# A change to a kernel

A Trainium2 kernel in raw Bass for eight cores. Each change is traced through the code before it is run; then its result is given, and at the end why.

## The inputs

From the reference program:

~~~python
kernel_name = 'mk_prb_d1_jaxref_r4_8de6b6'
~~~

The reference program's inputs, by name, type and shape, before any split over the cores:

~~~text
L0_attn_x: float32 [8, 1024, 256]
L0_attn_Wqkv_w: float32 [768, 256]
L0_attn_Wqkv_b: float32 [768]
L0_attn_gn_w: float32 [256]
L0_attn_gn_b: float32 [256]
L0_attn_out_w: float32 [256, 256]
L0_attn_out_b: float32 [256]
L0_ffn_mix_kernel: float32 [3, 256]
L0_ffn_W1: float32 [9, 256, 64]
L0_ffn_b1: float32 [9, 64]
L0_ffn_W2: float32 [9, 64, 256]
L0_ffn_b2: float32 [9, 256]
L0_ffn_Wo1: float32 [256, 64]
L0_ffn_bo1: float32 [64]
L0_ffn_Wo2: float32 [64, 9]
L0_ffn_bo2: float32 [9]
L0_ffn_gamma: float32 [256]
L0_ffn_beta: float32 [256]
~~~

## The kernel

This version passes the check below. Parts that the changes do not touch are left out, as marked.

~~~python
from contextlib import ExitStack
import concourse.bass as bass
from concourse import mybir
ALU = mybir.AluOpType
ACT = mybir.ActivationFunctionType
F32 = mybir.dt.float32
F32R = mybir.dt.float32r
BF16 = mybir.dt.bfloat16
AX_X = mybir.AxisListType.X
EPS = 1e-5
P = 128
GROUP = 4
GROUPS = 2
PAIRS = 4
TILES = 2 * PAIRS
# ... lines 16 to 18 left out
DH = 8
SPLIT_ROWS = 65
WARM = 13
def columns(E, NJ, D, DC):
    def places(parts):
        at, found = 0, {}
# ... lines 25 to 33 left out
def block_kernel(nc, x, early, late, w1, w2, attn_w, out):
    S, D = x.shape
    DC = D // P
    NJ = w2.shape[1]
    DM = NJ * P // 10
    E = NJ * P // DM - 1
# ... lines 40 to 51 left out
    with ctx:
        def sb(name, shape, dt=F32):
            return ctx.enter_context(nc.sbuf_tensor(name, shape, dt))
        def sem(name):
            return ctx.enter_context(nc.semaphore(name))
# ... lines 57 to 64 left out
        w2_last = sb("w2_last", [P, D], F32R)
        attn_w_sb = sb("attn_w_sb", [P, DC, 5 * D])
        wqkvT, wq, outwT = attn_w_sb[:, :, 0:3 * D], attn_w_sb[:, :, 3 * D:4 * D], attn_w_sb[:, :, 4 * D:5 * D]
# ... lines 68 to 74 stand in the diff
        warm_out = sb("warm_out", [P, 1])
        def part(tile, at, name):
            first, width = at[name]
            return tile[:, first:first + width]
        ident, bq_col, gnw_col, gnb_col, tap, b1_col, bo1_col = [
            part(early_sb, early_at, n) for n in ("ident", "bq", "gnw", "gnb", "tap", "b1", "bo1")]
        path_of, feature_rank, rank, part_rows, bo2, wo2, b2, rows, head_mask, head_mean, beta, out_b, gamma = [
            part(late_sb, late_at, n) for n in (
# ... lines 83 to 100 stand in the diff
        router_h = sb("router_h", [P, GROUPS, GT])
        score = sb("score", [P, GROUP, E])
        best = sb("best", [P, GROUP])
# ... lines 104 to 110 left out
        z_stats = sb("z_stats", [P, TILES, 6])
        z_mv = sb("z_mv", [P, TILES, 2])
        z_var = sb("z_var", [P, TILES])
# ... lines 114 to 128 stand in the diff
        ctx_mean, ctx_bias = ctx_cols[:, :, 0], ctx_cols[:, :, 1]
        head_avg = sb("head_avg", [P, DC])
        dev = sb("dev", [P, DC])
# ... lines 132 to 141 left out
        bank = [ctx.enter_context(nc.psum_tensor(f"ps_bank{i}", [P, 512], F32)) for i in range(8)]
        ps_t = [bank[0], bank[1]]
        ps_ffn = [bank[p % 2] for p in range(PAIRS)]
# ... lines 145 to 151 stand in the diff
        ps_value = bank[3]
        ps_bias = bank[3]
        ps_mask = bank[7]
        ps_h = [bank[i] for i in (5, 6, 0, 1, 5, 6, 5, 6, 5, 6)]
        ps_warm = bank[6]
        def before(n):
            return max((m for m in range(n) if ps_h[m] is ps_h[n]), default=None)
# ... lines 159 to 165 stand in the diff
         path_bias_ready, prep_ready) = [sem(n) for n in (
             "var_ready", "rstd_ready", "x_shift_ready", "xn_even_ready", "xn_odd_ready", "t_ready", "xnT_ready",
             "center_ready", "xm_ready", "xm_hi_ready", "xm_lo_ready", "w1_hi_ready", "w1_lo_ready",
             "w2_hi_ready", "w2_lo_ready", "w2_last_ready", "b1_ready", "bias_done", "path_bias_ready", "prep_ready")]
        (h_ready, router_ready, scores_done, choice_ready, route_done, chosen_ready, masked, hm_hi_ready,
         hm_lo_ready) = [sem(n) for n in (
             "h_ready", "router_ready", "scores_done", "choice_ready", "route_done", "chosen_ready", "masked",
             "hm_hi_ready", "hm_lo_ready")]
        (ffn_ready, z_ready, z_var_ready, z_rstd_ready, attn_ready, x_biased, combined, attn_copied, out_ready,
         late_out_ready, xnT_hi_ready,
# ... lines 176 to 189 stand in the diff
        POOL_LAST = 2
        def chunk(c):
            return slice(P * c, P * (c + 1))
        def pair(p):
            return slice(2 * p, 2 * p + 2)
        def halves(ps, n=512):
            return ps[:, 0:n].rearrange("p (c n) -> p c n", c=DC)
# ... lines 197 to 201 left out
        def _(sp):
            sp.dma_start(x_sb[:, pair(0), :], x_dram[0]).then_inc(x_in[0], 16)
            sp.dma_start(early_sb[:, :], early).then_inc(early_in, 16)
            for p in range(1, PAIRS):
                sp.dma_start(x_sb[:, pair(p), :], x_dram[p]).then_inc(x_in[p], 16)
# ... lines 207 to 210 left out
            for p in (0, 2, 1):
# ... lines 212 to 215 left out
                sp.dma_start(out_dram[p], out_sb[:, pair(p), :]).then_inc(stored, 16)
            for t in range(2):
                sp.wait_ge(late_out_ready, PAIRS - 1 - POOL_LAST + t + 1)
                sp.dma_start(out_dram[PAIRS - 1][:, t, :], out_sb[:, TILES - 2 + t, :]).then_inc(stored, 16)
            sp.wait_ge(stored, 16 * (PAIRS + 1))
        @block.gpsimd
        def _(pool):
            def x_pow(p):
                pool.wait_ge(var_ready, p + 1)
                nc.gpsimd.tensor_tensor(x_rstd[:, pair(p)], x_var[:, pair(p)], minus_half[:, :].to_broadcast([P, 2]),
                                        ALU.pow).then_inc(rstd_ready, 1)
            def w1_low(i):
                pool.wait_ge(w1_hi_ready, i + 1)
                cols = W1_PARTS[i]
                nc.gpsimd.tensor_tensor(w1_lo[:, :, cols], w1_sb[:, :, cols], w1_hi[:, :, cols].bitcast(F32),
                                        ALU.subtract).then_inc(w1_lo_ready, 1)
            def mixed_low(g, c):
                pool.wait_ge(xm_hi_ready, DC * g + c + 1)
                nc.gpsimd.tensor_tensor(xm_lo[:, g, c, :], xm[:, g, c, :], xm_hi[:, g, c, :].bitcast(F32),
                                        ALU.subtract).then_inc(xm_lo_ready, 1)
            def normalise_odd(p):
# ... lines 237 to 243 stand in the diff
                r = DM if j == LAST else P
                pool.wait_ge(hm_hi_ready, m + 1)
                nc.gpsimd.tensor_tensor(hm_lo[g][0:r, j, :], hm[0:r, m % SLOTS, :], hm_hi[g][0:r, j, :].bitcast(F32),
                                        ALU.subtract).then_inc(hm_lo_ready, 1)
            def w2_low():
                pool.wait_ge(w2_hi_ready, 1)
                nc.gpsimd.tensor_tensor(w2_lo[:, :, :], w2_sb[:, 0:LAST, :], w2_hi[:, 0:LAST, :].bitcast(F32),
                                        ALU.subtract).then_inc(w2_lo_ready, 1)
            def head_pow():
                pool.wait_ge(head_var_ready, 1)
                nc.gpsimd.tensor_tensor(head_rstd[:, :], head_var[:, :], minus_half[:, :].to_broadcast([P, DC]),
                                        ALU.pow).then_inc(head_rstd_ready, 1)
            def bias_x(p):
                pool.wait_ge(attn_row_ready, 1)
                nc.gpsimd.tensor_tensor(x_sb[:, pair(p), :], x_sb[:, pair(p), :],
                                        attn_row[:, :].rearrange("p (o n) -> p o n", o=1).to_broadcast([P, 2, D]),
                                        ALU.add).then_inc(x_biased, 1)
            def z_pow(p):
                pool.wait_ge(z_var_ready, p + 1)
                nc.gpsimd.tensor_tensor(z_rstd[:, pair(p)], z_var[:, pair(p)], minus_half[:, :].to_broadcast([P, 2]),
                                        ALU.pow).then_inc(z_rstd_ready, 1)
            def add_attention(p):
                pool.wait_ge(combined, p + 1)
                pool.wait_ge(attn_copied, p + 1)
                nc.gpsimd.tensor_tensor(out_sb[:, pair(p), :], x_sb[:, pair(p), :], attn_sb[:, p, :, :],
                                        ALU.add).then_inc(out_ready, 1)
            pool.wait_ge(half_made, 1)
# ... lines 271 to 301 left out
        def _(act):
            def w1_high(i):
# ... lines 304 to 306 left out
                nc.scalar.activation(w1_hi[:, :, cols], w1_sb[:, :, cols], ACT.Copy).then_inc(w1_hi_ready, 1)
            def w2_high():
                act.wait_ge(w2_in, 16)
                nc.scalar.activation(w2_hi[:, 0:LAST, :], w2_sb[:, 0:LAST, :], ACT.Copy)
                nc.scalar.activation(w2_hi[0:DM, LAST, :], w2_sb[0:DM, LAST, :], ACT.Copy)
                nc.scalar.activation(w2_last[:, :], w2_sb[:, LAST, :], ACT.Copy).then_inc(w2_hi_ready, 1)
            def transposed(p):
# ... lines 314 to 320 stand in the diff
                    nc.scalar.activation(xm[:, g, c, :], xnT[:, c, 1 + GT * g:1 + GT * (g + 1)], ACT.Copy,
                                         scale=tap[:, 1, c:c + 1]).then_inc(center_ready, 1)
            def mixed_high(g, c):
                act.wait_ge(xm_ready, DC * g + c + 1)
                nc.scalar.activation(xm_hi[:, g, c, :], xm[:, g, c, :], ACT.Copy).then_inc(xm_hi_ready, 1)
# ... lines 326 to 329 left out
            def choices(g):
                act.wait_ge(route_done, g + 1)
                nc.scalar.activation(chosen[:, g, :], ps_mask[:, :], ACT.Copy).then_inc(chosen_ready, 1)
            def hidden_high(m):
# ... lines 334 to 336 left out
                if j == LAST:
                    nc.scalar.activation(hm_lo[g][DM:P, j, :], hm[0:DM, m % SLOTS, :], ACT.Copy)
                nc.scalar.activation(hm_hi[g][0:r, j, :], hm[0:r, m % SLOTS, :], ACT.Copy).then_inc(hm_hi_ready, 1)
            def attention_high(g):
                act.wait_ge(xnT_ready, DC * 2 * (g + 1))
                nc.scalar.activation(xnT_hi[:, :, GT * g:GT * (g + 1)], xnT[:, :, 1 + GT * g:1 + GT * (g + 1)],
                                     ACT.Copy).then_inc(xnT_hi_ready, 1)
# ... lines 344 to 353 stand in the diff
            def copy_attention(p):
                act.wait_ge(attn_ready, p + 1)
                nc.scalar.activation(attn_sb[:, p, :, :], halves(ps_attn[p]), ACT.Copy).then_inc(attn_copied, 1)
            act.wait_ge(half_made, 1)
# ... lines 358 to 367 left out
            mixed_high(0, 1)
            center(1)
            w1_high(2)
# ... lines 371 to 389 stand in the diff
            attention_high(1)
            hidden_high(6)
            hidden_high(7)
            hidden_high(8)
            hidden_high(9)
            read(ps_chain, attn_hi[:, :, :], map_out_done, attn_hi_ready)
# ... lines 396 to 398 left out
        def _(dve):
# ... lines 400 to 404 left out
            def link(ins):
                dve.wait_ge(dve_done, done(ins))
            def x_statistics(p):
                dve.wait_ge(x_in[p], 16)
                for t in (2 * p, 2 * p + 1):
                    last = nc.vector.bn_stats(x_stats[:, t, :], x_sb[:, t, :])
                return done(last)
            def x_variance(p, after):
                dve.wait_ge(dve_done, after)
                dve.nop(nofuse=True)
                for t in (2 * p, 2 * p + 1):
                    last = nc.vector.bn_aggr(x_mv[:, t, :], x_stats[:, t, :])
                link(last)
                nc.vector.tensor_scalar(x_var[:, pair(p)], x_mv[:, pair(p), 1], EPS, None, ALU.add)\
                    .then_inc(var_ready, 1)
            def x_offset(p):
                dve.wait_ge(rstd_ready, p + 1)
                nc.vector.scalar_tensor_tensor(x_shift[:, pair(p)], x_mv[:, pair(p), 0], -1.0, x_rstd[:, pair(p)],
                                               ALU.mult, ALU.mult).then_inc(x_shift_ready, 1)
            def normalise_even(p):
# ... lines 425 to 431 stand in the diff
                for c in range(DC):
                    dve.wait_ge(center_ready, DC * g + c + 1)
                    left.append(done(nc.vector.scalar_tensor_tensor(
                        xm[:, g, c, :], xnT[:, c, GT * g:GT * (g + 1)], tap[:, 0, c:c + 1], xm[:, g, c, :],
                        ALU.mult, ALU.add)))
                dve.wait_ge(xnT_ready, DC * min(2 * g + 3, PAIRS))
                for c in range(DC):
                    dve.wait_ge(dve_done, left[c])
                    nc.vector.scalar_tensor_tensor(xm[:, g, c, :], xnT[:, c, 2 + GT * g:2 + GT * (g + 1)],
                                                   tap[:, 2, c:c + 1], xm[:, g, c, :],
                                                   ALU.mult, ALU.add).then_inc(xm_ready, 1)
            def bias_blocks():
# ... lines 444 to 454 stand in the diff
                hi, lo = slice(DM, RK), slice(RL, RL + E)
                for r in (hi, lo):
                    last = nc.vector.tensor_tensor(path_bias[r, :], ps_bias[r, 0:D], b2[r, :], ALU.add)
                link(last)
                for r in (hi, lo):
                    last = nc.vector.tensor_copy(w2_hi[r, LAST, :], path_bias[r, :])
                link(last)
                nc.vector.tensor_tensor(w2_hi[lo, LAST, :], path_bias[lo, :], w2_hi[lo, LAST, :].bitcast(F32),
                                        ALU.subtract).then_inc(path_bias_ready, 1)
            def w2_last_low():
                dve.wait_ge(w2_hi_ready, 1)
                nc.vector.tensor_tensor(w2_last[DM:P, :], w2_sb[DM:P, LAST, :], w2_last[DM:P, :].bitcast(F32),
                                        ALU.subtract).then_inc(w2_last_ready, 1)
            def choose(g):
                dve.wait_ge(scores_done, g + 1)
                link(nc.vector.tensor_tensor(score[:, :, :], ps_mask[:, 0:GROUP * E].rearrange("p (t e) -> p t e", e=E),
                                             bo2.rearrange("p (o e) -> p o e", o=1).to_broadcast([P, GROUP, E]),
                                             ALU.add))
                link(nc.vector.tensor_reduce(best[:, :], score[:, :, :], AX_X, ALU.max))
# ... lines 474 to 476 left out
                link(nc.vector.tensor_tensor(tied[:, :, :], tied[:, :, :],
                                             rank.rearrange("p (o e) -> p o e", o=1).to_broadcast([P, GROUP, E]),
                                             ALU.mult))
                nc.vector.tensor_reduce(choice[:, g, :], tied[:, :, :], AX_X, ALU.max).then_inc(choice_ready, 1)
# ... lines 481 to 484 left out
            def mask(m):
# ... lines 486 to 491 left out
                nc.vector.scalar_tensor_tensor(hm[0:r, m % SLOTS, :], chosen[0:r, g, :], feature_rank[0:r, j:j + 1],
                                               ps_h[n][0:r, :], ALU.is_equal, ALU.mult).then_inc(masked, 1)
            def attention_low(g):
                dve.wait_ge(xnT_hi_ready, g + 1)
                nc.vector.tensor_tensor(xnT_lo[:, :, GT * g:GT * (g + 1)], xnT[:, :, 1 + GT * g:1 + GT * (g + 1)],
# ... lines 497 to 531 stand in the diff
                nc.vector.tensor_copy(ctx_cols[:, :, :], ps_small[:, DC:3 * DC].rearrange("p (c n) -> p c n", n=2))\
                    .then_inc(means_ready, 1)
# ... lines 534 to 541 stand in the diff
                dve.wait_ge(avg_done, 1)
                nc.vector.tensor_copy(head_avg[:, :], ps_small[:, 3 * DC:4 * DC])
                link(nc.vector.tensor_tensor(dev[:, :], ctx_mean, ps_small[:, 3 * DC:4 * DC], ALU.subtract))
                return done(nc.vector.tensor_tensor(dev[:, :], dev[:, :], dev[:, :], ALU.mult))
            def feature_spread(after):
                dve.wait_ge(dve_done, after)
                nc.vector.scalar_tensor_tensor(second[:, :], square_sum[:, :], 1.0 / S, dev[:, :], ALU.mult,
                                               ALU.add).then_inc(second_ready, 1)
            def head_variance():
                dve.wait_ge(var_done, 1)
                nc.vector.tensor_scalar(head_var[:, :], ps_small[:, 4 * DC:5 * DC], EPS, None, ALU.add)\
                    .then_inc(head_var_ready, 1)
            def group_norm():
                dve.wait_ge(head_rstd_ready, 1)
                nc.vector.tensor_tensor(gn_shift[:, :], ctx_bias, head_avg[:, :], ALU.subtract)
                link(nc.vector.tensor_tensor(gn_scale[:, :], head_rstd[:, :], gnw_col, ALU.mult))
                dve.nop(nofuse=True)
                for c in range(DC):
                    last = nc.vector.tensor_scalar(outw_scaled[:, c, :], outwT[:, c, :], gn_scale[:, c:c + 1],
                                                   None, ALU.mult)
                last.then_inc(scaled_ready, 1)
                link(nc.vector.tensor_tensor(gn_shift[:, :], gn_shift[:, :], gn_scale[:, :], ALU.mult))
                nc.vector.tensor_tensor(gn_shift[:, :], gn_shift[:, :], gnb_col, ALU.add).then_inc(shift_ready, 1)
            def matrix_low():
                dve.wait_ge(attn_hi_ready, 1)
                nc.vector.tensor_tensor(attn_lo[:, :, :], halves(ps_chain), attn_hi[:, :, :].bitcast(F32),
                                        ALU.subtract).then_inc(attn_lo_ready, 1)
            def attention_row():
                dve.wait_ge(row_done, 1)
                nc.vector.tensor_tensor(attn_row[:, :], ps_row[:, 0:D], row_bias[:, :], ALU.add)\
                    .then_inc(attn_row_ready, 1)
            def z_rows(p):
# ... lines 574 to 580 stand in the diff
                    last = nc.vector.bn_stats(z_stats[:, 2 * p + t, :], z[:, p % 2, t, :])
                return done(last)
            def z_moments(p, after):
                dve.wait_ge(dve_done, after)
                dve.nop(nofuse=True)
                for t in range(2):
                    last = nc.vector.bn_aggr(z_mv[:, 2 * p + t, :], z_stats[:, 2 * p + t, :])
                link(last)
                nc.vector.tensor_scalar(z_var[:, pair(p)], z_mv[:, pair(p), 1], EPS, None, ALU.add)\
                    .then_inc(z_var_ready, 1)
                for t in range(2):
                    last = nc.vector.scalar_tensor_tensor(z[:, p % 2, t, :], z[:, p % 2, t, :],
                                                          z_mv[:, 2 * p + t, 0:1], gamma, ALU.subtract, ALU.mult)
                return done(last)
            def combine(p, after):
# ... lines 596 to 598 left out
                dve.nop(nofuse=True)
                for t in range(2 * p, 2 * p + 2):
                    last = nc.vector.scalar_tensor_tensor(x_sb[:, t, :], z[:, p % 2, t % 2, :], z_rstd[:, t:t + 1],
                                                          x_sb[:, t, :], ALU.mult, ALU.add)
                last.then_inc(combined, 1)
            def final(p, parts):
# ... lines 605 to 607 left out
                for t in range(0, 2, n):
                    tiles = slice(2 * p + t, 2 * p + t + n)
                    nc.vector.tensor_tensor(out_sb[:, tiles, :], halves(ps_attn[p])[:, t:t + n, :], x_sb[:, tiles, :],
# ... lines 611 to 616 stand in the diff
            after = [x_statistics(0)]
            x_variance(0, after[0])
# ... lines 619 to 630 left out
            dve.wait_ge(early_in, 16)
            nc.vector.tensor_copy(ident_bf[:, :], ident)
# ... lines 633 to 655 stand in the diff
            feature_means()
            mask(5)
# ... lines 658 to 683 left out
        def _(pe):
            mm = nc.tensor.matmul
            def split_mm(ps, parts, started=False, ended=True):
                todo = [(a, r) for lh, ll, rh, rl in parts for a, r in ((lh, rh), (lh, rl), (ll, rh))]
                for i, (a, r) in enumerate(todo):
                    last = mm(ps, a, r, start=(i == 0 and not started), stop=(i == len(todo) - 1 and ended))
                return last
            def square(ps, lhs, rhs):
                for m in range(DC):
                    for c in range(DC):
                        last = mm(ps[:, D * m:D * (m + 1)], lhs(c, m), rhs(c), start=(c == 0), stop=(c == DC - 1))
                return last
            def transposes(p):
                pe.wait_ge(xn_even_ready, p + 1)
                pe.wait_ge(xn_odd_ready, p + 1)
                if p >= 2:
                    pe.wait_ge(xnT_ready, DC * (p - 1))
                for c in range(DC):
                    for t in range(2):
                        last = nc.tensor.transpose(ps_t[p % 2][:, PT * c + P * t:PT * c + P * (t + 1)],
                                                   xn[:, 2 * p + t, chunk(c)], ident)
                last.then_inc(t_ready, 1)
# ... lines 706 to 712 stand in the diff
                        last = mm(ps_bias[at:at + E, 0:D], b1_blocks[0:r, j, :], w2_sb[0:r, j, :],
# ... lines 714 to 722 stand in the diff
                    pe.wait_ge(masked, MASKS.index(before(n)) + 1)
                elif n >= 2:
                    pe.wait_ge(xnT_ready, DC * PAIRS)
                for c in range(DC):
                    pe.wait_ge(xm_hi_ready, DC * g + c + 1)
                    mm(ps_h[n][:, :], w1_hi[:, c, chunk(j)], xm_hi[:, g, c, :], start=(c == 0), stop=False)
                    pe.wait_ge(w1_lo_ready, w1_part(j))
                    mm(ps_h[n][:, :], w1_lo[:, c, chunk(j)], xm_hi[:, g, c, :], start=False, stop=False)
            def hidden_end(n):
                g, j = ORDER[n]
                for c in range(DC):
                    pe.wait_ge(xm_lo_ready, DC * g + c + 1)
                    last = mm(ps_h[n][:, :], w1_hi[:, c, chunk(j)], xm_lo[:, g, c, :], start=False,
                              stop=(c == DC - 1))
                last.then_inc(h_ready, 1)
            def hidden(n):
                hidden_begin(n)
                hidden_end(n)
# ... lines 741 to 756 left out
            def ffn(p, t):
# ... lines 758 to 767 left out
                ps, hi, lo = ps_ffn[p][:, D * t:D * (t + 1)], hm_hi[g], hm_lo[g]
                split_mm(ps, [(hi[:, j, toks], lo[:, j, toks], w2_hi[:, j, :], w2_lo[:, j, :])
                              for j in range(LAST)], ended=False)
                mm(ps, hi[:, LAST, toks], w2_hi[:, LAST, :], start=False, stop=False)
                last = mm(ps, lo[:, LAST, toks], w2_last[:, :], start=False, stop=True)
                if t == 1:
                    last.then_inc(ffn_ready, 1)
            def attention(p):
# ... lines 776 to 782 left out
                for t in range(2):
                    toks = slice(P * (2 * p + t), P * (2 * p + t + 1))
                    last = split_mm(ps_attn[p][:, D * t:D * (t + 1)],
# ... lines 786 to 848 stand in the diff
                    last = mm(ps_small[:, DC + 2 * c:DC + 2 * (c + 1)], kv[:, c, :], q_cols[:, c, :], start=True,
# ... lines 850 to 858 stand in the diff
            def head_spread():
                pe.wait_ge(second_ready, 1)
# ... lines 861 to 866 stand in the diff
                pe.wait_ge(shift_ready, 1)
                for c in range(DC):
                    last = mm(ps_row[:, 0:D], gn_shift[:, c:c + 1].to_broadcast([P, P]), outwT[:, c, :],
                              start=(c == 0), stop=(c == DC - 1))
                last.then_inc(row_done, 1)
            pe.wait_ge(warm_made, 1)
            for _i in range(WARM):
                mm(ps_warm[:, :], warm[:, 0:P], warm[:, :], start=True, stop=True)
            pe.wait_ge(early_in, 16)
            transposes(0)
            gram_tile(0)
            transposes(1)
            gram_tile(1)
            gram_tile(2)
# ... lines 881 to 910 stand in the diff
            hidden(6)
            head_spread()
            hidden(7)
            ffn(0, 0)
            ffn(0, 1)
            hidden(8)
            hidden(9)
# ... lines 918 to 921 left out
            for p in range(2, PAIRS):
                ffn(p, 0)
                ffn(p, 1)
            for p in range(PAIRS):
                attention(p)
def kernel(**inputs):
# ... lines 928 to 932 left out
    B, S, D = a["attn_x"].shape
    E, DM = a["ffn_b1"].shape
    NJ = (E + 1) * DM // P
    LAST = NJ - 1
    DC = D // P
# ... lines 938 to 958 left out
    part_rows = np.zeros((P, 1), f)
# ... lines 960 to 971 left out
    late = packed(late_places, {
        "path_of": path_of.reshape(NJ, P, E).transpose(1, 0, 2).reshape(P, NJ * E),
        "feature_rank": as_cols(feature_rank), "rank": np.tile(np.arange(E, 0, -1, dtype=f), (P, 1)),
        "part_rows": part_rows, "bo2": np.tile(a["ffn_bo2"], (P, 1)), "wo2": at_rows(E, [(DM, a["ffn_Wo2"])]),
        "b2": at_rows(D, [(DM, a["ffn_b2"]), (DM + 32, a["ffn_b2"])]),
        "rows": np.tile(a["attn_Wqkv_b"][D:], (P, 1)), "head_mask": same_head, "head_mean": same_head / DH,
# ... lines 978 to 997 left out
~~~

## The check

Each version is built for the chip and then run in the instruction-level simulator with its race detector on. The run must end, and the outputs must be finite and agree with the reference within bounds. A version can fail by a data race, a semaphore race, a deadlock, NaN or inf, wrong values, a read of memory that it has not written, or a refusal by the build. The simulator fills memory that was never written with NaN and refuses most reads of bytes that still belong to an earlier tile.

## Change 1, to the kernel above

~~~diff
--- before.py
+++ after.py
@@ -68,7 +68,6 @@
         b1_blocks = sb("b1_blocks", [P, NJ, E])
         path_bias = sb("path_bias", [P, D])
         ident_bf = sb("ident_bf", [P, P], BF16)
-        bk_parts = sb("bk_parts", [SPLIT_ROWS, D], F32R)
         row_bias = sb("row_bias", [P, D])
         minus_half = sb("minus_half", [P, 1])
         warm = sb("warm", [P, 512], BF16)
@@ -83,18 +82,17 @@
                 "path_of", "feature_rank", "rank", "part_rows", "bo2", "wo2", "b2", "rows", "head_mask",
                 "head_mean", "beta", "out_b", "gamma")]
         tap = tap.rearrange("p (j c) -> p j c", c=DC)
-        bk_row, bv_row = rows[0:SPLIT_ROWS, 0:D], rows[0:SPLIT_ROWS, D:2 * D]
+        bk_rows, bv_rows = rows[:, 0:D], rows[:, D:2 * D]
         x_sb = sb("x_sb", [P, TILES, D])
         x_stats = sb("x_stats", [P, TILES, 6])
         x_mv = sb("x_mv", [P, TILES, 2])
         x_var = sb("x_var", [P, TILES])
         x_rstd = sb("x_rstd", [P, TILES])
         x_shift = sb("x_shift", [P, TILES])
-        xn = sb("xn", [P, TILES, D])
+        xn = sb("xn", [P, TILES, D + 1])
         xnT = sb("xnT", [P, DC, S + 2])
         xnT_hi = sb("xnT_hi", [P, DC, S], F32R)
         xnT_lo = sb("xnT_lo", [P, DC, S], F32R)
-        col_sum = sb("col_sum", [P, DC, PAIRS])
         xm = sb("xm", [P, GROUPS, DC, GT])
         xm_hi = sb("xm_hi", [P, GROUPS, DC, GT], F32R)
         xm_lo = sb("xm_lo", [P, GROUPS, DC, GT], F32R)
@@ -114,15 +112,19 @@
         z_rstd = sb("z_rstd", [P, TILES])
         out_sb = x_sb
         tok_sum = sb("tok_sum", [P, DC])
-        sum_rows = sb("sum_rows", [SPLIT_ROWS, 2, D], F32R)
-        v_row = sb("v_row", [SPLIT_ROWS, D])
-        v_parts = sb("v_parts", [SPLIT_ROWS, D], F32R)
+        minus_mean = sb("minus_mean", [P, DC])
+        sum_rows = sb("sum_rows", [P, D])
+        mean_value = sb("mean_value", [P, D])
         gram = sb("gram", [P, DC, D])
-        gram_v = sb("gram_v", [P, DC, D])
+        gram_qv = sb("gram_qv", [P, DC, 2 * DC, P + 1])
+        bk_picked = sb("bk_picked", [P, DC, P])
+        bk_col = sb("bk_col", [P, DC])
+        key_sum = sb("key_sum", [P, DC])
+        kv_full = sb("kv_full", [P, DC, P])
         kv = sb("kv", [P, DC, P])
+        query_gram = sb("query_gram", [P, DC, P])
         mapT = sb("mapT", [P, DC, D])
-        map_ = sb("map_", [P, DC, D])
-        quad = sb("quad", [P, DC, D])
+        quad = sb("quad", [P, DC, P])
         square_sum = sb("square_sum", [P, DC])
         q_cols = sb("q_cols", [P, DC, 2])
         ctx_cols = sb("ctx_cols", [P, DC, 2])
@@ -145,7 +147,10 @@
         ps_gram = bank[2]
         ps_turned = bank[4]
         ps_row = bank[2]
-        ps_map = bank[2]
+        ps_gram_qv = [bank[4], bank[2]]
+        ps_kv = bank[3]
+        ps_query = bank[4]
+        ps_quad = bank[2]
         ps_small = bank[3]
         ps_attn = [bank[2 + p % 2] for p in range(PAIRS)]
         ps_chain = bank[4]
@@ -159,7 +164,7 @@
         x_in = [sem(f"x_in{p}") for p in range(PAIRS)]
         early_in, late_in, w1_in, w2_in, attn_w_in = [
             sem(n) for n in ("early_in", "late_in", "w1_in", "w2_in", "attn_w_in")]
-        warm_made, half_made = sem("warm_made"), sem("half_made")
+        warm_made, half_made, ones_made = sem("warm_made"), sem("half_made"), sem("ones_made")
         dve_done = sem("dve_done")
         (var_ready, rstd_ready, x_shift_ready, xn_even_ready, xn_odd_ready, t_ready, xnT_ready, center_ready, xm_ready,
          xm_hi_ready, xm_lo_ready, w1_hi_ready, w1_lo_ready, w2_hi_ready, w2_lo_ready, w2_last_ready, b1_ready, bias_done,
@@ -176,14 +181,14 @@
          xnT_lo_ready) = [sem(n) for n in (
              "ffn_ready", "z_ready", "z_var_ready", "z_rstd_ready", "attn_ready", "x_biased", "combined", "attn_copied",
              "out_ready", "late_out_ready", "xnT_hi_ready", "xnT_lo_ready")]
-        (tok_sum_ready, sum_row_done, sum_parts_ready, v_row_done, v_parts_ready, gram_done,
-         gram_ready, gram_upper_ready, gram_turned, gram_v_done, gram_v_ready, kv_done, kv_ready, mapT_done, mapT_ready, map_done,
-         map_ready, q_sum_done, q_cols_ready, means_done, means_ready, quad_done, second_ready, avg_done, var_done, head_var_ready,
+        (gram_done, tok_sum_ready, spread_done, sum_rows_ready, value_done, value_ready, bk_ready,
+         gram_ready, gram_upper_ready, gram_turned, gram_qv_done, gram_qv_ready, kv_done, query_done, query_ready, kv_ready,
+         mapT_done, mapT_ready, q_cols_ready, means_done, means_ready, quad_done, second_ready, avg_done, var_done, head_var_ready,
          head_rstd_ready, shift_ready, scaled_ready, map_out_done, attn_hi_ready, attn_lo_ready, row_done,
          attn_row_ready) = [sem(n) for n in (
-             "tok_sum_ready", "sum_row_done", "sum_parts_ready", "v_row_done", "v_parts_ready", "gram_done",
-             "gram_ready", "gram_upper_ready", "gram_turned", "gram_v_done", "gram_v_ready", "kv_done", "kv_ready",
-             "mapT_done", "mapT_ready", "map_done", "map_ready", "q_sum_done", "q_cols_ready", "means_done", "means_ready", "quad_done",
+             "gram_done", "tok_sum_ready", "spread_done", "sum_rows_ready", "value_done", "value_ready", "bk_ready",
+             "gram_ready", "gram_upper_ready", "gram_turned", "gram_qv_done", "gram_qv_ready", "kv_done", "query_done",
+             "query_ready", "kv_ready", "mapT_done", "mapT_ready", "q_cols_ready", "means_done", "means_ready", "quad_done",
              "second_ready", "avg_done", "var_done", "head_var_ready", "head_rstd_ready", "shift_ready",
              "scaled_ready", "map_out_done", "attn_hi_ready", "attn_lo_ready", "row_done", "attn_row_ready")]
         stored = sem("stored")
@@ -237,7 +242,7 @@
                 pool.wait_ge(x_shift_ready, p + 1)
                 pool.nop(nofuse=True)
                 t = 2 * p + 1
-                nc.gpsimd.tensor_scalar(xn[:, t, :], x_sb[:, t, :], x_rstd[:, t:t + 1], x_shift[:, t:t + 1],
+                nc.gpsimd.tensor_scalar(xn[:, t, 0:D], x_sb[:, t, :], x_rstd[:, t:t + 1], x_shift[:, t:t + 1],
                                         ALU.mult, ALU.add).then_inc(xn_odd_ready, 1)
             def hidden_low(m):
                 g, j = ORDER[MASKS[m]]
@@ -314,7 +319,7 @@
                 act.wait_ge(t_ready, p + 1)
                 for c in range(DC):
                     nc.scalar.activation(xnT[:, c, 1 + PT * p:1 + PT * (p + 1)], ps_t[p % 2][:, PT * c:PT * (c + 1)],
-                                         ACT.Copy, accum_out=col_sum[:, c, p:p + 1]).then_inc(xnT_ready, 1)
+                                         ACT.Copy).then_inc(xnT_ready, 1)
             def center(g):
                 act.wait_ge(xnT_ready, DC * 2 * (g + 1))
                 for c in range(DC):
@@ -344,10 +349,20 @@
             def read(ps, dst, done, ready):
                 act.wait_ge(done, 1)
                 nc.scalar.activation(dst, halves(ps), ACT.Copy).then_inc(ready, 1)
-            def gram_upper():
-                act.wait_ge(gram_done, 1)
-                nc.scalar.activation(gram[:, 0, :], ps_gram[:, 0:D], ACT.Copy).then_inc(gram_upper_ready, 1)
-                nc.scalar.activation(gram[:, 1, P:D], ps_gram[:, D + P:2 * D], ACT.Copy)
+            def token_rows():
+                act.wait_ge(spread_done, 1)
+                nc.scalar.activation(sum_rows[:, :], ps_chain[:, 0:D], ACT.Copy).then_inc(sum_rows_ready, 1)
+            def gram_queries_values():
+                for m in range(DC):
+                    act.wait_ge(gram_qv_done, m + 1)
+                    nc.scalar.activation(gram_qv[:, m, :, 0:P],
+                                         ps_gram_qv[m][:, :].rearrange("p (a n) -> p a n", n=P),
+                                         ACT.Copy).then_inc(gram_qv_ready, 1)
+            def query_products():
+                act.wait_ge(query_done, 1)
+                nc.scalar.activation(query_gram[:, :, :],
+                                     ps_query[:, 0:DC * (P + 1)].rearrange("p (c n) -> p c n", n=P + 1)[:, :, 0:P],
+                                     ACT.Copy).then_inc(query_ready, 1)
             def gram_lower():
                 act.wait_ge(gram_turned, 1)
                 nc.scalar.activation(gram[:, 1, 0:P], ps_turned[:, 0:P], ACT.Copy).then_inc(gram_ready, 1)
@@ -371,19 +386,19 @@
             router(0)
             mixed_high(1, 0)
             mixed_high(1, 1)
-            gram_upper()
+            token_rows()
             choices(0)
             gram_lower()
             hidden_high(0)
             router(1)
-            read(ps_chain, gram_v[:, :, :], gram_v_done, gram_v_ready)
+            gram_queries_values()
             hidden_high(1)
             hidden_high(2)
+            query_products()
             w2_high()
             choices(1)
-            read(ps_map, map_[:, :, :], map_done, map_ready)
+            read(ps_chain, mapT[:, :, :], mapT_done, mapT_ready)
             hidden_high(3)
-            read(ps_chain, mapT[:, :, :], mapT_done, mapT_ready)
             attention_high(0)
             hidden_high(4)
             hidden_high(5)
@@ -425,7 +440,7 @@
                 dve.wait_ge(x_shift_ready, p + 1)
                 dve.nop(nofuse=True)
                 t = 2 * p
-                nc.vector.tensor_scalar(xn[:, t, :], x_sb[:, t, :], x_rstd[:, t:t + 1], x_shift[:, t:t + 1],
+                nc.vector.tensor_scalar(xn[:, t, 0:D], x_sb[:, t, :], x_rstd[:, t:t + 1], x_shift[:, t:t + 1],
                                         ALU.mult, ALU.add).then_inc(xn_even_ready, 1)
             def mix(g):
                 left = []
@@ -444,11 +459,12 @@
                 nc.vector.tensor_tensor(b1_blocks[:, :, :], path_of.rearrange("p (j e) -> p j e", e=E),
                                         b1_col.rearrange("p (j a) -> p j a", a=1).to_broadcast([P, NJ, E]),
                                         ALU.mult).then_inc(b1_ready, 1)
-            def constants():
-                link(nc.vector.tensor_scalar(bk_parts[:, :], bk_row, part_rows[0:SPLIT_ROWS, :], float(S),
-                                             ALU.mult, ALU.mult))
-                nc.vector.scalar_tensor_tensor(bk_parts[64:65, :], bk_row[64:65, :], float(S),
-                                               bk_parts[64:65, :].bitcast(F32), ALU.mult, ALU.subtract)
+            def key_bias():
+                for c in range(DC):
+                    last = nc.vector.scalar_tensor_tensor(bk_picked[:, c, :], bk_rows[:, chunk(c)], 1.0, ident, ALU.mult,
+                                                          ALU.mult, accum_out=bk_col[:, c:c + 1])
+                last.then_inc(bk_ready, 1)
+            def row_biases():
                 nc.vector.tensor_tensor(row_bias[:, :], beta, out_b, ALU.add).then_inc(prep_ready, 1)
             def path_biases():
                 dve.wait_ge(bias_done, 1)
@@ -497,35 +513,42 @@
                                         xnT_hi[:, :, GT * g:GT * (g + 1)].bitcast(F32),
                                         ALU.subtract).then_inc(xnT_lo_ready, 1)
             def token_sum():
-                dve.wait_ge(xnT_ready, DC * PAIRS)
-                nc.vector.tensor_reduce(tok_sum[:, :], col_sum[:, :, :], AX_X, ALU.add).then_inc(tok_sum_ready, 1)
-            def sum_parts():
-                dve.wait_ge(sum_row_done, 1)
-                s_row = ps_chain[:, 0:D]
-                nc.vector.tensor_scalar(sum_rows[:, 0, :], s_row[0:SPLIT_ROWS, :], part_rows[0:SPLIT_ROWS, :], None,
-                                        ALU.mult)
-                link(nc.vector.tensor_scalar(sum_rows[:, 1, :], s_row[0:SPLIT_ROWS, :], -1.0 / S, None, ALU.mult))
-                nc.vector.tensor_tensor(sum_rows[64:65, 0, :], s_row[64:65, :], sum_rows[64:65, 0, :].bitcast(F32),
-                                        ALU.subtract)
-                nc.vector.scalar_tensor_tensor(sum_rows[32:33, 1, :], s_row[32:33, :], -1.0 / S,
-                                               sum_rows[32:33, 1, :].bitcast(F32), ALU.mult,
-                                               ALU.subtract).then_inc(sum_parts_ready, 1)
-            def mean_value():
-                dve.wait_ge(v_row_done, 1)
-                link(nc.vector.scalar_tensor_tensor(v_row[:, :], ps_value[0:SPLIT_ROWS, 0:D], 1.0 / S, bv_row,
-                                                    ALU.mult, ALU.add))
-                link(nc.vector.tensor_copy(v_parts[:, :], v_row[:, :]))
-                nc.vector.tensor_tensor(v_parts[32:33, :], v_row[32:33, :], v_parts[32:33, :].bitcast(F32),
-                                        ALU.subtract).then_inc(v_parts_ready, 1)
+                dve.wait_ge(gram_done, 1)
+                sums = ps_gram[:, D:D + P + 2:P + 1]
+                nc.vector.tensor_copy(tok_sum[:, :], sums).then_inc(tok_sum_ready, 1)
+                nc.vector.tensor_scalar(minus_mean[:, :], sums, -1.0 / S, None, ALU.mult)
+                for c in range(DC):
+                    nc.vector.tensor_copy(gram_qv[:, c, :, P], ps_gram[:, D + (P + 1) * c:D + (P + 1) * c + 1]
+                                          .to_broadcast([P, 2 * DC]))
+            def centre_gram():
+                dve.wait_ge(sum_rows_ready, 1)
+                dve.nop(nofuse=True)
+                nc.vector.scalar_tensor_tensor(gram[:, 0, :], sum_rows[:, :], minus_mean[:, 0:1], ps_gram[:, 0:D],
+                                               ALU.mult, ALU.add).then_inc(gram_upper_ready, 1)
+                nc.vector.scalar_tensor_tensor(gram[:, 1, P:D], sum_rows[:, P:D], minus_mean[:, 1:2],
+                                               ps_gram[:, D + 1:D + 1 + P], ALU.mult, ALU.add).then_inc(gram_upper_ready, 1)
+            def value_mean():
+                dve.wait_ge(value_done, 1)
+                nc.vector.scalar_tensor_tensor(mean_value[:, :], ps_value[:, 0:D], 1.0 / S, bv_rows, ALU.mult,
+                                               ALU.add).then_inc(value_ready, 1)
             def head_blocks():
                 dve.wait_ge(kv_done, 1)
-                nc.vector.tensor_tensor(kv[:, :, :], halves(ps_chain, DC * P),
+                dve.wait_ge(bk_ready, 1)
+                link(nc.vector.scalar_tensor_tensor(key_sum[:, :], bk_col[:, :], float(S), ps_kv[:, P:2 * (P + 1):P + 1],
+                                                    ALU.mult, ALU.add))
+                dve.wait_ge(value_ready, 1)
+                dve.nop(nofuse=True)
+                for c in range(DC):
+                    last = nc.vector.scalar_tensor_tensor(kv_full[:, c, :], mean_value[:, chunk(c)], key_sum[:, c:c + 1],
+                                                          ps_kv[:, (P + 1) * c:(P + 1) * c + P], ALU.mult, ALU.add)
+                link(last)
+                nc.vector.tensor_tensor(kv[:, :, :], kv_full[:, :, :],
                                         head_mask.rearrange("p (o n) -> p o n", o=1).to_broadcast([P, DC, P]),
                                         ALU.mult).then_inc(kv_ready, 1)
             def query_columns():
-                dve.wait_ge(q_sum_done, 1)
+                dve.wait_ge(query_done, 1)
                 nc.vector.tensor_copy(q_cols[:, :, 1], bq_col)
-                nc.vector.scalar_tensor_tensor(q_cols[:, :, 0], ps_small[:, 0:DC], 1.0 / S, bq_col, ALU.mult,
+                nc.vector.scalar_tensor_tensor(q_cols[:, :, 0], ps_query[:, P:2 * (P + 1):P + 1], 1.0 / S, bq_col, ALU.mult,
                                                ALU.add).then_inc(q_cols_ready, 1)
             def feature_means():
                 dve.wait_ge(means_done, 1)
@@ -534,8 +557,8 @@
             def quadratic():
                 dve.wait_ge(quad_done, 1)
                 for c in range(DC):
-                    last = nc.vector.scalar_tensor_tensor(quad[:, c, :], ps_chain[:, D * c:D * (c + 1)], 1.0,
-                                                          mapT[:, c, :], ALU.mult, ALU.mult,
+                    last = nc.vector.scalar_tensor_tensor(quad[:, c, :], ps_quad[:, chunk(c)], 1.0,
+                                                          kv[:, c, :], ALU.mult, ALU.mult,
                                                           accum_out=square_sum[:, c:c + 1])
                 return done(last)
             def deviations():
@@ -574,7 +597,7 @@
                 dve.wait_ge(ffn_ready, p + 1)
                 if p >= 2:
                     dve.wait_ge(combined, p - 1)
-                nc.vector.tensor_tensor(z[:, p % 2, :, :], halves(ps_ffn[p]), xn[:, pair(p), :],
+                nc.vector.tensor_tensor(z[:, p % 2, :, :], halves(ps_ffn[p]), xn[:, pair(p), 0:D],
                                         ALU.add).then_inc(z_ready, 1)
                 dve.wait_ge(z_ready, p + 1)
                 for t in range(2):
@@ -611,6 +634,7 @@
                                             ALU.add).then_inc(late_out_ready, 1)
             nc.vector.memset(warm[:, :], 0.0).then_inc(warm_made, 1)
             nc.vector.memset(minus_half[:, :], -0.5).then_inc(half_made, 1)
+            nc.vector.memset(xn[:, :, D:D + 1], 1.0).then_inc(ones_made, 1)
             for at in (0, S + 1):
                 nc.vector.memset(xnT[:, :, at:at + 1], 0.0)
             nc.vector.memset(w2_hi[DM:P, LAST, :].bitcast(F32), 0.0)
@@ -633,23 +657,24 @@
             x_offset(3)
             normalise_even(3)
             mix(0)
+            mix(1)
             token_sum()
             dve.wait_ge(late_in, 16)
             bias_blocks()
-            constants()
-            sum_parts()
-            mix(1)
+            key_bias()
+            centre_gram()
+            value_mean()
             choose(0)
-            mean_value()
             path_rows(0)
             mask(0)
             mask(1)
             path_biases()
             mask(2)
+            row_biases()
             choose(1)
+            query_columns()
             head_blocks()
             mask(3)
-            query_columns()
             w2_last_low()
             path_rows(1)
             mask(4)
@@ -706,7 +731,7 @@
             def bias_products():
                 pe.wait_ge(b1_ready, 1)
                 pe.wait_ge(w2_in, 16)
-                pe.wait_ge(v_parts_ready, 1)
+                pe.wait_ge(value_ready, 1)
                 for j in range(NJ):
                     r = DM if j == LAST else P
                     for at in (DM, RL):
@@ -714,9 +739,16 @@
                                   start=(j == 0), stop=(j == LAST), skip_group_check=True)
                 last.then_inc(bias_done, 1)
             def gram_tile(t):
-                for c in range(DC):
-                    mm(ps_gram[:, D * c + P * c:D * (c + 1)], xn[:, t, chunk(c)], xn[:, t, P * c:D],
-                       start=(t == 0 and c == 0), stop=False, skip_group_check=True)
+                if t == 0:
+                    pe.wait_ge(ones_made, 1)
+                at = 0
+                for c in range(DC):
+                    n = D + 1 - P * c
+                    last = mm(ps_gram[:, at:at + n], xn[:, t, chunk(c)], xn[:, t, P * c:D + 1],
+                              start=(t == 0 and c == 0), stop=(t == TILES - 1 and c == DC - 1), skip_group_check=True)
+                    at += n
+                if t == TILES - 1:
+                    last.then_inc(gram_done, 1)
             def hidden_begin(n):
                 g, j = ORDER[n]
                 if before(n) is not None:
@@ -786,63 +818,49 @@
                                     [(xnT_hi[:, c, toks], xnT_lo[:, c, toks], attn_hi[:, c, :], attn_lo[:, c, :])
                                      for c in range(DC)])
                 last.then_inc(attn_ready, 1)
-            def sum_row():
+            def token_spread():
                 pe.wait_ge(tok_sum_ready, 1)
                 for c in range(DC):
-                    last = nc.tensor.transpose(ps_chain[0:SPLIT_ROWS, chunk(c)],
-                                               tok_sum[:, c:c + 1].to_broadcast([P, SPLIT_ROWS]), ident)
-                last.then_inc(sum_row_done, 1)
+                    last = nc.tensor.transpose(ps_chain[:, chunk(c)], tok_sum[:, c:c + 1].to_broadcast([P, P]), ident)
+                last.then_inc(spread_done, 1)
             def value_row():
                 pe.wait_ge(attn_w_in, 16)
                 for c in range(DC):
-                    last = mm(ps_value[0:SPLIT_ROWS, 0:D], tok_sum[:, c:c + 1].to_broadcast([P, SPLIT_ROWS]),
+                    last = mm(ps_value[:, 0:D], tok_sum[:, c:c + 1].to_broadcast([P, P]),
                               wqkvT[:, c, 2 * D:3 * D], start=(c == 0), stop=(c == DC - 1))
-                last.then_inc(v_row_done, 1)
-            def centre_gram():
-                pe.wait_ge(sum_parts_ready, 1)
-                for c in range(DC):
-                    last = mm(ps_gram[:, D * c + P * c:D * (c + 1)], sum_rows[:, 0, chunk(c)], sum_rows[:, 1, P * c:D],
-                              start=False, stop=(c == DC - 1), skip_group_check=True)
-                last.then_inc(gram_done, 1)
+                last.then_inc(value_done, 1)
             def gram_transpose():
                 pe.wait_ge(gram_upper_ready, 1)
                 nc.tensor.transpose(ps_turned[:, 0:P], gram[:, 0, P:D], ident).then_inc(gram_turned, 1)
-            def gram_values():
+            def gram_queries_values():
                 pe.wait_ge(gram_ready, 1)
-                pe.wait_ge(v_parts_ready, 1)
+                pe.wait_ge(gram_upper_ready, 2)
                 for m in range(DC):
                     for c in range(DC):
-                        mm(ps_chain[:, D * m:D * (m + 1)], gram[:, c, chunk(m)], wqkvT[:, c, 2 * D:3 * D],
-                           start=(c == 0), stop=False)
-                    last = mm(ps_chain[:, D * m:D * (m + 1)], sum_rows[:, 0, chunk(m)], v_parts[:, :], start=False,
-                              stop=True)
-                last.then_inc(gram_v_done, 1)
+                        last = mm(ps_gram_qv[m][:, :], gram[:, c, chunk(m)],
+                                  wqkvT.rearrange("p c (a n) -> p c a n", n=D)[:, c, 0:3:2, :],
+                                  start=(c == 0), stop=(c == DC - 1))
+                    last.then_inc(gram_qv_done, 1)
             def keys_values():
-                pe.wait_ge(gram_v_ready, 1)
-                pe.wait_ge(prep_ready, 1)
-                for m in range(DC):
-                    for c in range(DC):
-                        mm(ps_chain[:, chunk(m)], wqkvT[:, c, D + P * m:D + P * (m + 1)], gram_v[:, c, chunk(m)],
-                           start=(c == 0), stop=False)
-                    last = mm(ps_chain[:, chunk(m)], bk_parts[:, chunk(m)], v_parts[:, chunk(m)], start=False, stop=True)
-                last.then_inc(kv_done, 1)
-            def maps():
-                pe.wait_ge(kv_ready, 1)
-                for m in range(DC):
-                    for c in range(DC):
-                        last = mm(ps_map[:, D * m + P * c:D * m + P * (c + 1)], wq[:, c, chunk(m)], kv[:, c, :],
-                                  start=True, stop=True)
-                last.then_inc(map_done, 1)
-                for c in range(DC):
-                    last = mm(ps_chain[:, D * c:D * (c + 1)], kv[:, c, :], wq[:, c, :], start=True, stop=True)
-                last.then_inc(mapT_done, 1)
-            def query_sums():
+                pe.wait_ge(gram_qv_ready, DC)
                 pe.wait_ge(path_bias_ready, 1)
                 for m in range(DC):
                     for c in range(DC):
-                        last = mm(ps_small[:, m:m + 1], wqkvT[:, c, chunk(m)], tok_sum[:, c:c + 1], start=(c == 0),
-                                  stop=(c == DC - 1))
-                last.then_inc(q_sum_done, 1)
+                        last = mm(ps_kv[:, (P + 1) * m:(P + 1) * (m + 1)], wqkvT[:, c, D + P * m:D + P * (m + 1)],
+                                  gram_qv[:, c, DC + m, :], start=(c == 0), stop=(c == DC - 1))
+                last.then_inc(kv_done, 1)
+                for m in range(DC):
+                    for c in range(DC):
+                        last = mm(ps_query[:, (P + 1) * m:(P + 1) * (m + 1)], wqkvT[:, c, chunk(m)],
+                                  gram_qv[:, c, m, :], start=(c == 0), stop=(c == DC - 1))
+                last.then_inc(query_done, 1)
+            def maps():
+                pe.wait_ge(kv_ready, 1)
+                pe.wait_ge(q_cols_ready, 1)
+                pe.wait_ge(query_ready, 1)
+                for c in range(DC):
+                    last = mm(ps_chain[:, D * c:D * (c + 1)], kv[:, c, :], wq[:, c, :], start=True, stop=True)
+                last.then_inc(mapT_done, 1)
             def means():
                 pe.wait_ge(q_cols_ready, 1)
                 for c in range(DC):
@@ -850,9 +868,9 @@
                               stop=True)
                 last.then_inc(means_done, 1)
             def quadratic_form():
-                pe.wait_ge(map_ready, 1)
-                pe.wait_ge(mapT_ready, 1)
-                square(ps_chain, lambda c, m: map_[:, c, chunk(m)], lambda c: gram[:, c, :]).then_inc(quad_done, 1)
+                for c in range(DC):
+                    last = mm(ps_quad[:, chunk(c)], query_gram[:, c, :], kv[:, c, :], start=True, stop=True)
+                last.then_inc(quad_done, 1)
             def head_average():
                 pe.wait_ge(means_ready, 1)
                 mm(ps_small[:, 3 * DC:4 * DC], head_mean, ctx_mean, start=True, stop=True).then_inc(avg_done, 1)
@@ -861,6 +879,7 @@
                 mm(ps_small[:, 4 * DC:5 * DC], head_mean, second[:, :], start=True, stop=True).then_inc(var_done, 1)
             def output_map():
                 pe.wait_ge(scaled_ready, 1)
+                pe.wait_ge(mapT_ready, 1)
                 square(ps_chain, lambda c, m: mapT[:, c, chunk(m)], lambda c: outw_scaled[:, c, :])\
                     .then_inc(map_out_done, 1)
             def output_row():
@@ -881,30 +900,27 @@
             transposes(2)
             gram_tile(3)
             transposes(3)
-            for t in range(4, 7):
+            for t in range(4, 8):
                 gram_tile(t)
-            sum_row()
             hidden_begin(0)
-            gram_tile(7)
             hidden_begin(1)
+            token_spread()
             hidden_end(0)
             hidden_end(1)
             value_row()
             scores(0)
-            centre_gram()
             hidden(2)
             route(0)
             gram_transpose()
             hidden(3)
             bias_products()
-            gram_values()
+            gram_queries_values()
             scores(1)
             hidden(4)
             keys_values()
-            query_sums()
             route(1)
+            hidden(5)
             maps()
-            hidden(5)
             means()
             quadratic_form()
             head_average()
~~~

### Trace

1. Hunks in order.
- Buffers: `bk_parts`, `col_sum`, `v_row`, `v_parts`, `gram_v`, `map_` go. `minus_mean`, `mean_value`, `gram_qv`, `bk_picked`, `bk_col`, `key_sum`, `kv_full`, `query_gram` come. `xn` gains a column; `sum_rows` and `quad` change shape.
- Banks: `ps_gram_qv` is banks 4 and 2, `ps_kv` 3, `ps_query` 4, `ps_quad` 2.
- Semaphores are renamed; `ones_made` is new.
- Pool: `normalise_odd` writes `0:D`.
- ACT: `token_rows`, `gram_queries_values`, `query_products` replace older reads; the accumulator output goes.
- DVE: `token_sum`, `centre_gram`, `value_mean`, `head_blocks`, `query_columns`, `quadratic`, `key_bias` are rewritten; `mix(1)` moves ahead of `token_sum`.
- PE: `gram_tile` takes the ones column; later products and their order change.

2. Does the widened gram fit and index correctly? D = 256, DC = 2. For c=0, n = 257 at columns 0..256; for c=1, n = 129 at 257..385. All lie in bank 2 (512 columns). `start` holds only at t=0, c=0; it clears the bank's bits, so c=1's first write overwrites and t=1..7 add. `sums` is `ps_gram[:, 256:386:129]`, columns 256 and 385, the two token sums. `ps_gram[:, D + 1:D + 1 + P]` is 257..384, the lower diagonal block. The ones come from `memset(xn[:, :, D:D + 1], 1.0).then_inc(ones_made, 1)` and PE waits for it at t=0. Tiles 4..7 follow `transposes(3)`, which waits for both halves of `xn`. The indices hold.

3. Is the new algebra right? `gram` becomes G - s s^T/S. `0:3:2` picks the query and value thirds, 512 columns, one bank. Blocks 0..1 of `gram_qv` are queries and 2..3 values, so `DC + m` is the value chunk. Column P of each block holds s, so `ps_kv` column 128 (and 257) is Wk s. Then `key_sum` = S·bk + Wk s, and multiplying by the mean value restores the uncentred product. `bk_col` is the diagonal picked with `ident`. These agree.

4. `quadratic` sums along the value axis, leaving one number per query row rather than per value feature. Does that lose the answer? `second` goes only through `head_mean`, which averages over a head. `kv` is masked to head blocks, so the total over a head is identical either way. Values survive.

5. Bank 4 in time: `token_spread` writes it, `token_rows` reads it, and `gram_transpose` waits for `gram_upper_ready`, which lies behind `sum_rows_ready`. `gram_lower` reads, and the m=0 product waits for `gram_ready`. ACT reads it and `keys_values` waits for `gram_qv_ready` = 2. `maps` overwrites only after `q_cols_ready` and `query_ready`. The PE sides are closed.

6. Banks 2 and 3: the m=1 product into bank 2 waits for `gram_upper_ready` = 2, the last DVE read. `bias_products` waits for `value_ready`; `keys_values` waits for `path_bias_ready`; `means` comes after the `kv_ready` wait. `quadratic_form` follows both ACT reads. No PE write overlaps a reader.

7. Can ACT and DVE meet in one bank? `query_products` has `act.wait_ge(query_done, 1)` and reads `ps_query`; `query_columns` has `dve.wait_ge(query_done, 1)` and reads `ps_query[:, P:2 * (P + 1):P + 1]`. Both are bank 4, all partitions, with one releasing event. ACT may still be in `hidden_high(2)` and DVE in `choose(1)`, but no line puts one read behind the other: `query_ready` and `q_cols_ready` are waited for only by PE. The Trainium skill's PSUM page says ScalarE and VectorE reads of one bank and quadrant collide, reads against reads included. This is an unordered bank conflict.

8. Is `minus_mean` ordered before its read? `token_sum` issues the `tok_sum` copy with `.then_inc(tok_sum_ready, 1)`, and only afterwards `tensor_scalar(minus_mean[:, :], ...)`, with no increment. The reader is `centre_gram` on the same engine, taking `minus_mean[:, 0:1]` as a pointer scalar. Between them stand two copies, the `late_in` wait, `bias_blocks`, `key_bias` and the wait for `sum_rows_ready`.

9. Does `sum_rows_ready` carry the write? It comes from ACT after `spread_done`, from PE after `tok_sum_ready`, which belongs to the instruction before the `minus_mean` write. ACT's earlier `mixed_high(1, c)` depends on `mix(1)`, also before it. `b1_ready` and `bk_ready` are later increments, but DVE waits for neither before `centre_gram`. The nop is a sequencer instruction and waits for no completion. The Trainium skill's VectorE page says the drain does not make a same-engine read-after-write safe; it also measured that one intervening operation removed staleness. Here five stand between, so the value would very probably be right, yet no semaphore orders the pair. Elsewhere such pairs have `link` or a wait, as `bk_ready` does in `head_blocks`.

10. Other same-engine pairs: `key_sum` is linked and `mean_value` has its own wait on `value_ready`. `bk_col` has `bk_ready`. `kv_full` is linked. `gram_qv` column P reaches PE through `gram_upper_ready` = 2, which follows it on DVE. `row_bias` has many links between write and use. Only `minus_mean` lacks one.

11. Deadlock: PE `token_spread` needs `gram_done` and `mix(1)`, which needs `center(1)` on ACT, issued earlier. `value_row` precedes `scores(0)`, matching `value_mean` before `choose(0)`. PE issues `keys_values` before `route(1)`, so DVE's `choose(1)`, `query_columns`, `head_blocks` all proceed; `maps` after `hidden(5)` needs only those. ACT reads `mapT` after `choices(1)`, matching PE. No cycle appears in the printed lines; some wait lines are left out.

12. Operands: each `scalar_tensor_tensor` has at most one PSUM tensor; Pool touches none. SBUF shrinks, since about 11 KiB goes and about 10 KiB comes.

13. Weighing: values, bank reuse against PE and progress hold. `minus_mean` is met first: its read has no semaphore behind its write on any schedule. The concurrent ACT and DVE reads of bank 4 come next. Both are unordered accesses, so a data race is the forecast. The doubt is whether in-order execution on DVE and read-only bank sharing are tolerated by the detector.

Verdict before the run: it fails with a data race (chance of passing: 30 in 100).

### Result

The version failed with a data race.

~~~text
RaceCondition: Single-core race (core 0)
READ(minus_mean) without proper synchronization with prior op WRITE(minus_mean) which is DVE instruction #45, but this READ is only synchronized with DVE instructions through #44.
Prior Instruction I-332 : DVE TensorScalarPtr out=[dt.float32@minus_mean_set:[[2, 128], [1, 2]]] in=[dt.float32@ps_bank2_set+256:[[512, 128], [129, 2]], -0.0009765625] op0=AluOpType.mult reverse0=False op1=AluOpType.bypass reverse1=False apply_transpose=False is_tensor_scalar_addr=False is_scalar_tensor_tensor=False is_tensor_tensor_scan=False negate_second_output=False 
Current Instruction I-341 : DVE TensorScalarPtr out=[dt.float32@gram_set:[[512, 128], [1, 256]]] in=[dt.float32@sum_rows_set:[[256, 128], [1, 256]], dt.float32@minus_mean_set:[[2, 128], [1, 1]], dt.float32@ps_bank2_set:[[512, 128], [1, 256]]] op0=AluOpType.mult reverse0=False op1=AluOpType.add reverse1=False apply_transpose=False is_tensor_scalar_addr=False is_scalar_tensor_tensor=True is_tensor_tensor_scan=False negate_second_output=False  update:S[gram_upper_ready]++1
~~~

## Trying a fix

Steps 8 and 9 found it: DVE #45 (I-332) writes `minus_mean`, and the read in I-341 is ordered only through #44, the `tok_sum` copy. A `link` on the write supplies the wait. Step 7's unordered bank 4 reads are closed by `query_ready`.

~~~diff
--- before.py
+++ after.py
@@ -517,5 +517,5 @@
                 sums = ps_gram[:, D:D + P + 2:P + 1]
                 nc.vector.tensor_copy(tok_sum[:, :], sums).then_inc(tok_sum_ready, 1)
-                nc.vector.tensor_scalar(minus_mean[:, :], sums, -1.0 / S, None, ALU.mult)
+                link(nc.vector.tensor_scalar(minus_mean[:, :], sums, -1.0 / S, None, ALU.mult))
                 for c in range(DC):
                     nc.vector.tensor_copy(gram_qv[:, c, :, P], ps_gram[:, D + (P + 1) * c:D + (P + 1) * c + 1]
@@ -548,4 +548,5 @@
             def query_columns():
                 dve.wait_ge(query_done, 1)
+                dve.wait_ge(query_ready, 1)
                 nc.vector.tensor_copy(q_cols[:, :, 1], bq_col)
                 nc.vector.scalar_tensor_tensor(q_cols[:, :, 0], ps_query[:, P:2 * (P + 1):P + 1], 1.0 / S, bq_col, ALU.mult,
~~~

The wait inside `link` puts `minus_mean` behind a counted completion before both `centre_gram` reads. `query_ready` needs ACT only through `hidden_high(2)`, whose `mask(2)` precedes `query_columns` on DVE, so no cycle appears. No count is compared with a literal on `dve_done`, and no space is added. The printed same-engine pairs otherwise hold. The remaining risk is a hidden fault in left-out waits or wrong values in the new algebra. Chance of passing: 82 in 100.

The patched version passed the check.

The pass confirms that the `link` clears the reported pair; it was not run on a chip. The `query_ready` hunk was not tested alone, so it is not proven. By the code, the first hunk orders the reported pair; it also holds back the `gram_qv` copies, which a wait in `centre_gram` would not do. The second orders the two reads of bank 4. That `hidden_high(2)` needs only `mask(2)`, and how `link` counts, rest on left-out lines.

## Why change 1 failed

A wait orders a same-engine read only behind instructions up to the one whose increment starts its chain; this rule is read from the message. Before the change no such pair existed: `sum_parts` scaled by the immediate `-1.0 / S`, and `query_columns` read bank 3 while ACT's reads of the gram and map products were in banks 2 and 4.

On a chip harm is unclear: the Trainium skill's VectorE page withholds safety from the drain, but one intervening DVE operation removed the staleness that it measured.

The trace in hindsight. The forecast was right. Steps 8 and 9 decided it.

One clause of step 11 is too narrow: `maps` also waits for `query_ready`, which ACT's `query_products` raises, not only for the DVE work named there; the conclusion is unaffected. The count "five stand between" holds.

Step 7 named a second hazard, ACT and DVE both reading bank 4 after `query_done`. In the patched version `query_columns` also waits for `query_ready`, which comes after ACT's read. Whether the detector would report that pair was not run, since no try left it in place; the PSUM page counts such reads as a collision on the chip.

Step 11 rested partly on left-out lines; the passing run, with the same instruction order and two more waits, supports it.

To carry over. When a write is added beside an instruction whose increment starts a chain through other engines, check that the write is issued before that instruction, or has a wait of its own, if a later read on the same engine relies on the chain. When two engines access one PSUM bank, check that a semaphore orders the accesses or that they are in different quadrants, even if both only read; two engines released by one semaphore are not ordered by it.
